# A change to a kernel

A Trainium2 kernel in raw Bass. Each change is traced through the code before it is run; then its result is given, and at the end why.

## The inputs

From the reference program:

~~~python
kernel_name = 'mk_xattn_seq_d1_seqx_r2_0a0028'
~~~

The reference program's inputs, by name, type and shape:

~~~text
x: float32 [16, 512, 512]
ctx_1024: float32 [16, 77, 512]
L0_xattn_Wq: float32 [512, 512]
L0_xattn_bq: float32 [512]
L0_xattn_Wk: float32 [512, 512]
L0_xattn_bk: float32 [512]
L0_xattn_Wv: float32 [512, 512]
L0_xattn_bv: float32 [512]
L0_xattn_Wo: float32 [512, 512]
L0_xattn_bo: float32 [512]
L0_xattn_ln_gamma: float32 [512]
L0_xattn_ln_beta: float32 [512]
~~~

## The kernel

This version passes the check below. Parts that the changes do not touch are left out, as marked.

~~~python
from contextlib import ExitStack
import concourse.bass as bass
from concourse import mybir
F32 = mybir.dt.float32
F32R = mybir.dt.float32r
ALU = mybir.AluOpType
ACT = mybir.ActivationFunctionType
AX_X = mybir.AxisListType.X
P = 128
D = 512
KC = D // P
DK = 32
HC = P // DK
NCH = D // P
HALF = 2 * HC
KP = 3 * DK
PAIR = 2 * NCH
EPS = 1e-5
LAG_SPLIT = -5
LAG_LOAD_X = -6
LAG_SCORE = 3
LAG_PV = 4
LAG_OUT = 8
LAG_NORM = 9
LAG_NORMALIZE = 10
LAG_SCALE = 11
LAG_STORE = 11
WO_SLOTS = (1, 3)
ROWS_SLOT = 5
V_FIRST = 2
V_LATE = 8
# ... lines 32 to 34 left out
    def back(self, lag):
        return Slot(self.u, self.k - lag)
    def over(self, d, plus=0, times=1):
        return self.u * (PAIR // d * times) + (self.k // d + plus) * times
    def valid(self, n):
        return not isinstance(self.u, int) or 0 <= PAIR * self.u + self.k < n
    def is_first(self):
        return isinstance(self.u, int) and PAIR * self.u + self.k == 0
# ... lines 43 to 46 left out
    for _, value in waits:
        if not isinstance(value, int):
            engine.compute_val(value)
    for sem, value in waits:
        at_least(engine, sem, value)
def v_tiles(B, S2):
    late = B * S2 - V_LATE * P
    assert P < late <= V_FIRST * P
    return [(0, P), (P, late - P)] + [(late + P * k, P) for k in range(V_LATE)]
def v_row(i):
    return (i + V_FIRST) % 4
def v_stores(tiles, row):
    return 16 * len([i for i in tiles if v_row(i) == row])
def v_products(nc, keep, bank, cxh, cxl, kc, m):
    wvh, wvl = keep["wvh"], keep["wvl"]
    for n, (x, w) in enumerate(((cxh, wvh), (cxh, wvl), (cxl, wvh))):
        last = nc.tensor.matmul(bank[0:m, :], x, w[:, kc, :],
                                start=(kc == 0 and n == 0), stop=(kc == KC - 1 and n == 2))
    return last
def project_context(nc, a, keep, kh_dram, kl_dram, v_dram, B, S2):
    NK = B * S2
    NT = 3
    N1 = NK - V_LATE * P
    cuts = [0, N1, (N1 + NK) // 2, NK]
    tiles_k = [(c, cuts[i], cuts[i + 1]) for c in range(KC) for i in range(NT)]
    tiles_v = v_tiles(B, S2)[:V_FIRST]
    PK = 2 * NT
    CX = 3
    xt, xh, xl, y, wvh, wvl, bv_row = (keep[n] for n in ("xt", "xh", "xl", "y", "wvh", "wvl", "bv_row"))
    xt_in, xh_ready, xl_ready, v_stored, v_summed, v_out = (
        keep[n] for n in ("xt_in", "xh_ready", "xl_ready", "v_stored", "v_summed", "v_out"))
    with ExitStack() as ctx:
        def sb(name, shape, dt):
            return ctx.enter_context(nc.sbuf_tensor(name, shape, dt))
        def sem(name):
            return ctx.enter_context(nc.semaphore(name))
        cx = sb("cx", [P, CX, NK], F32)
        cx1 = [sb(n, [P, KC, N1], F32R) for n in ("cx1h", "cx1l")]
        cx2 = keep["cx2"]
        w_raw = [sb(f"w_raw{i}", [P, KC, D], F32) for i in range(2)]
        wkh, wkl = sb("wkh", [P, KC, D], F32R), sb("wkl", [P, KC, D], F32R)
        kth, ktl = sb("kth", [P, 2, NK], F32R), sb("ktl", [P, 2, NK], F32R)
        bk_col = sb("bk_col", [P, KC], F32)
        pk = [ctx.enter_context(nc.psum_tensor(f"pk{i}", [P, D], F32)) for i in range(PK)]
        pv = [ctx.enter_context(nc.psum_tensor(f"pvv{i}", [P, D], F32)) for i in range(2)]
        wk_in, cx_in = ([sem(f"{n}_in{i}") for i in range(KC)] for n in ("wk", "cx"))
        biases_in, wv_in, wq_in = (sem(n) for n in ("biases_in", "wv_in", "wq_in"))
        kv_high, kv_low, q_high, q_low = (sem(n) for n in ("kv_high", "kv_low", "wq_high", "wq_low"))
        k_summed, k_high_out, k_low_out = sem("k_summed"), sem("k_high_out"), sem("k_low_out")
        k_stored = [sem(f"k_stored{i}") for i in range(2)]
        sel_ready = sem("sel_ready")
        first = [part for kc in range(KC) for part in (
            (w_raw[0][:, kc, :], wkh[:, kc, :], wkl[:, kc, :]),
            (cx[:, kc % CX, 0:N1], cx1[0][:, kc, :], cx1[1][:, kc, :]),
            (cx[:, kc % CX, N1:NK].rearrange("p (k n) -> p k n", k=V_LATE), cx2[0][:, :, kc, :], cx2[1][:, :, kc, :]))]
        first += [(w_raw[1][:, kc, :], wvh[:, kc, :], wvl[:, kc, :]) for kc in range(KC)]
        second = [(w_raw[0][:, kc, :], keep["wqh"][:, kc, :], keep["wql"][:, kc, :]) for kc in range(KC)]
        with nc.Block() as block:
            @block.sync
            def _(sp):
                def load_xt(n):
                    if n >= 2:
                        sp.wait_ge(xh_ready, n - 1)
                        sp.wait_ge(xl_ready, n - 1)
                    sp.dma_start(xt[:, n % 2, :], a["x_t"][0, P * n:P * (n + 1), :]).then_inc(xt_in[n % 2], 16)
                def by_chunk(w):
                    return w.rearrange("(c p) n -> p c n", p=P)
                for kc in range(KC):
                    sp.dma_start(w_raw[0][:, kc, :], a["Wk"][P * kc:P * (kc + 1), :]).then_inc(wk_in[kc], 16)
                    if kc >= CX:
                        sp.wait_ge(kv_high, 3 * (kc - CX) + 3)
                        sp.wait_ge(kv_low, 3 * (kc - CX) + 3)
                    sp.dma_start(cx[:, kc % CX, :], a["ctx_t"][P * kc:P * (kc + 1), :]).then_inc(cx_in[kc], 16)
                sp.dma_start(bk_col[:], a["bk"]).then_inc(biases_in, 16)
                sp.dma_start(keep["bq_col"][:], a["bq"]).then_inc(keep["bq_in"], 16)
                sp.dma_start(bv_row[:], a["bv"].partition_broadcast(P)).then_inc(biases_in, 16)
                sp.dma_start(w_raw[1][:], by_chunk(a["Wv"])).then_inc(wv_in, 16)
                load_xt(0)
                load_xt(1)
                sp.wait_ge(kv_high, 3 * KC)
                sp.wait_ge(kv_low, 3 * KC)
                sp.dma_start(w_raw[0][:], by_chunk(a["Wq"])).then_inc(wq_in, 16)
                for c in range(KC):
                    sp.wait_ge(k_high_out, NT * (c + 1))
                    sp.wait_ge(k_low_out, NT * (c + 1))
                    for t, dst in ((kth, kh_dram), (ktl, kl_dram)):
                        sp.dma_start(dst[P * c:P * (c + 1), :], t[:, c % 2, :].bitcast(F32)).then_inc(k_stored[c % 2], 16)
                    if c == 1:
                        load_xt(2)
                        load_xt(3)
                for i in range(2):
                    sp.wait_ge(k_stored[i], 16 * KC)
            @block.scalar
            def _(act):
                def high(part, signal):
                    raw, hi, _ = part
                    nc.scalar.copy(hi, raw).then_inc(signal, 1)
                def k_high(i):
                    c, lo, hi = tiles_k[i]
                    act.wait_ge(k_summed, i + 1)
                    if c >= 2:
                        act.wait_ge(k_stored[c % 2], 32)
                    nc.scalar.activation(kth[:, c % 2, lo:hi], pk[i % PK][:, 0:hi - lo], ACT.Identity,
                                         bias=bk_col[:, c:c + 1]).then_inc(k_high_out, 1)
                def x_high(n):
                    act.wait_ge(xt_in[n % 2], 16 * (n // 2 + 1))
                    nc.scalar.copy(xh[:, 0, n, :], xt[:, n % 2, :]).then_inc(xh_ready, 1)
                for kc in range(KC):
                    act.wait_ge(wk_in[kc], 16)
                    high(first[3 * kc], kv_high)
                    act.wait_ge(cx_in[kc], 16)
                    high(first[3 * kc + 1], kv_high)
                    high(first[3 * kc + 2], kv_high)
                act.wait_ge(biases_in, 32)
                for i in range(PK):
                    k_high(i)
                act.wait_ge(wv_in, 16)
                for kc in range(KC):
                    high(first[3 * KC + kc], kv_high)
                x_high(0)
                x_high(1)
                act.wait_ge(wq_in, 16)
                for i in range(PK, 2 * PK):
                    k_high(i)
                    if i - PK < KC:
                        high(second[i - PK], q_high)
                x_high(2)
                x_high(3)
            @block.vector
            def _(dve):
                def low(i):
                    raw, hi, lo = first[i]
                    dve.wait_ge(kv_high, i + 1)
                    nc.vector.tensor_tensor(lo, raw, hi.bitcast(F32), ALU.subtract).then_inc(kv_low, 1)
                def k_low(i):
                    c, lo, hi = tiles_k[i]
                    dve.wait_ge(k_high_out, i + 1)
                    if c >= 2:
                        dve.wait_ge(k_stored[c % 2], 32)
                    nc.vector.scalar_tensor_tensor(
                        out=ktl[:, c % 2, lo:hi], in0=pk[i % PK][:, 0:hi - lo], scalar=bk_col[:, c:c + 1],
                        in1=kth[:, c % 2, lo:hi].bitcast(F32), op0=ALU.add, op1=ALU.subtract).then_inc(k_low_out, 1)
                for i in range(3 * KC):
                    low(i)
                dve.wait_ge(biases_in, 32)
                for i in range(PK):
                    k_low(i)
                for kc in range(KC):
                    low(3 * KC + kc)
                for i in range(PK, 2 * PK):
                    k_low(i)
                for i, (r, n) in enumerate(tiles_v):
                    dve.wait_ge(v_summed, i + 1)
                    nc.vector.tensor_tensor(y[0:n, v_row(i), :], pv[i % 2][0:n, :], bv_row[0:n, :],
                                            ALU.add).then_inc(v_out, 1)
            @block.gpsimd
            def _(pool):
                nc.gpsimd.memset(keep["kb0"][:].bitcast(F32), 0.0).then_inc(keep["kb0_zeroed"], 1)
                nc.gpsimd.memset(keep["minus_half"][:], -0.5)
                sel = keep["sel"]
                nc.gpsimd.memset(sel[:], 0.0).then_inc(sel_ready, 1)
                for b in range(KP // DK):
                    pool.wait_ge(sel_ready, b + 1)
                    nc.gpsimd.affine_select(out=sel[:], in_=sel[:], compare_op=ALU.not_equal, fill=1.0, base=-DK * b,
                                            pattern=[[-1, DK]], channel_multiplier=1).then_inc(sel_ready, 1)
                def x_low(n):
                    pool.wait_ge(xh_ready, n + 1)
                    nc.gpsimd.tensor_tensor(xl[:, 0, n, :], xt[:, n % 2, :], xh[:, 0, n, :].bitcast(F32),
                                            ALU.subtract).then_inc(xl_ready, 1)
                x_low(0)
                x_low(1)
                for i, (raw, hi, lo) in enumerate(second):
                    pool.wait_ge(q_high, i + 1)
                    nc.gpsimd.tensor_tensor(lo, raw, hi.bitcast(F32), ALU.subtract).then_inc(q_low, 1)
                x_low(2)
                x_low(3)
            @block.tensor
            def _(pe):
                def k_products(i, kc):
                    c, lo, hi = tiles_k[i]
                    bank = pk[i % PK][:, 0:hi - lo]
                    if hi <= N1:
                        cxh, cxl = (t[:, kc, :] for t in cx1)
                    else:
                        half = V_LATE // 2
                        k = half * (lo > N1)
                        cxh, cxl = (t[:, k:k + half, kc, :] for t in cx2)
                        bank = bank.rearrange("p (k n) -> p k n", k=half)
                    for n, (w, x) in enumerate(((wkh, cxh), (wkh, cxl), (wkl, cxh))):
                        last = nc.tensor.matmul(bank, w[:, kc, P * c:P * (c + 1)], x,
                                                start=(kc == 0 and n == 0), stop=(kc == KC - 1 and n == 2))
                    if kc == KC - 1:
                        last.then_inc(k_summed, 1)
                for kc in range(KC):
                    for i in range(PK):
                        if i < 2:
                            pe.wait_ge(kv_low, 3 * kc + 2 + i)
                        k_products(i, kc)
                for i in range(PK, 2 * PK):
                    pe.wait_ge(k_low_out, i - PK + 1)
                    for kc in range(KC):
                        k_products(i, kc)
                pe.wait_ge(kv_low, 4 * KC)
                for i, (r, m) in enumerate(tiles_v):
                    if i >= 2:
                        pe.wait_ge(v_out, i - 1)
                    for kc in range(KC):
                        cxh, cxl = (t[:, kc, r:r + m] for t in cx1)
                        last = v_products(nc, keep, pv[i % 2], cxh, cxl, kc, m)
                    last.then_inc(v_summed, 1)
def attend(nc, a, keep, kh_dram, kl_dram, v_dram, out, B, S, S2):
    NG = B * NCH
    QT = S // P
    NM = B * QT
    NS = NM - QT
    assert QT == NCH and B % 2 == 0
    SCALE = float(DK) ** -0.5
    QI = 3 * DK
    KR = QI + 1
    QB = S // DK
    wqh, wql, woh, wol, bq_col = (keep[n] for n in ("wqh", "wql", "woh", "wol", "bq_col"))
    xt, xh, xl, y, sel, minus_half, bv_row = (
        keep[n] for n in ("xt", "xh", "xl", "y", "sel", "minus_half", "bv_row"))
    ch, cl = keep["ch"], keep["cl"]
    xt_in, xh_ready, xl_ready, v_stored, v_summed, v_out = (
        keep[n] for n in ("xt_in", "xh_ready", "xl_ready", "v_stored", "v_summed", "v_out"))
    tiles_v = v_tiles(B, S2)
    VT = len(tiles_v)
# ... lines 275 to 277 left out
    with ExitStack() as ctx:
        def sb(name, shape, dt):
            return ctx.enter_context(nc.sbuf_tensor(name, shape, dt))
        def psum(name):
            return ctx.enter_context(nc.psum_tensor(name, [P, 512], F32))
        def sem(name):
            return ctx.enter_context(nc.semaphore(name))
# ... lines 285 to 287 left out
        kb = [keep["kb0"], sb("kb1", [P, NCH, HC * S2], F32R)]
# ... lines 289 to 291 left out
        part = sb("part", [KP, HC * QB], F32)
        rec = sb("rec", [P, QB], F32)
        rden = sb("rden", [P, S], F32)
        cx = sb("cxt", [P, S], F32)
# ... lines 296 to 303 left out
        kb_in = keep["kb_in"]
# ... lines 305 to 322 left out
        xb_ready, rstd_ready, scaled, y_done, cl_ready, kb1_zeroed, xb_last_ready, wo_low = (
            sem(n) for n in ("xb_ready", "rstd_ready", "scaled", "y_done", "cl_ready", "kb1_zeroed",
                             "xb_last_ready", "wo_low"))
        Z_DMAS, KB_DMAS, KS_DMAS, MX_DMAS = 3 * HC, HC, 3, P // DK
# ... lines 327 to 353 left out
        def run(engine, slot, end=NG + LAG_PV):
# ... lines 355 to 363 left out
        kh_dram, kl_dram = (k.rearrange("d (b k) -> b d k", k=S2) for k in (kh_dram, kl_dram))
        block = ctx.enter_context(nc.Block())
        @block.sync
        def _(sp):
            def load_kb(b):
                i = b.k // NCH % 2
                all_at_least(sp, (a_summed, b.over(NCH, -1, NCH * QT)))
                src = kh_dram[b.over(NCH)]
                for j in range(HC):
                    sp.dma_start(kb[i][DK * j:DK * (j + 1), :, S2 * j:S2 * (j + 1)].bitcast(F32),
                                 src.rearrange("(c j d) k -> j d c k", j=HC, d=DK)[j]).then_inc(kb_in[i], 16)
            def load_ks(b):
                i = b.k // NCH % 2
# ... lines 377 to 388 left out
            def load_xt(n):
                all_at_least(sp, (xh_ready, n.over(1, -1)), (xl_ready, n.over(1, -1)))
                sp.dma_start(xt[:, n.k % 2, :], xt_dram[n.over(1)]).then_inc(xt_in[n.k % 2], 16)
            sp.wait_ge(keep["kb0_zeroed"], 1)
            for j in range(HC):
                sp.dma_start(kb[0][DK * j:DK * (j + 1), :, S2 * j:S2 * (j + 1)].bitcast(F32),
                             kh_dram[0].rearrange("(c j d) k -> j d c k", j=HC, d=DK)[j]).then_inc(kb_in[0], 16)
            for n in range(KC, -LAG_LOAD_X):
                load_xt(Slot(0, n))
            for i in range(V_FIRST):
                r, n = tiles_v[i]
                sp.wait_ge(v_out, i + 1)
                sp.dma_start(v_dram.rearrange("b k d -> (b k) d")[r:r + n, :],
                             y[0:n, v_row(i), :]).then_inc(v_stored[v_row(i)], 16)
            def load_wo(kc):
                if kc >= 2:
                    sp.wait_ge(wo_high, kc - 1)
                    sp.wait_ge(wo_low, kc - 1)
                sp.dma_start(xn[:, kc % 2, :], a["Wo"][P * kc:P * (kc + 1), :]).then_inc(wo_in[kc % 2], 16)
# ... lines 408 to 419 left out
            def slot(g):
                if g.k % 2 == 0 and g.back(2).valid(NG) and not is_last(g.back(1)):
                    load_maxima(g.back(2))
                if g.k % NCH == 0 and g.valid(NG):
                    load_ks(g)
                if g.k % NCH == 2 and g.valid(NG):
                    load_v(g.back(2))
                if g.k % NCH == 1 and g.back(1 - NCH).valid(NG):
                    if g.back(1).is_first():
                        sp.wait_ge(kb1_zeroed, 1)
                    load_kb(g.back(1 - NCH))
                if g.k % 2 == 1 and g.back(1).valid(NG):
                    c = g.back(1)
                    i = c.k // 2 % 2
                    all_at_least(sp, (qh_ready, c.over(1, 2)), (s_summed, c.over(2, -1, HALF)))
                    for part in range(2):
                        load_z(part, i, qh)
                    if is_last(g):
                        load_maxima(c)
                    else:
                        all_at_least(sp, (ql_ready, c.over(1, 2)))
                        load_z(2, i, ql)
                if g.back(LAG_STORE).valid(NS):
                    store(g.back(LAG_STORE))
                if g.back(WO_SLOTS[0] + 1).is_first():
                    load_wo(2)
                    load_wo(3)
# ... lines 447 to 462 left out
        def _(pe):
            def project_q(g, kc):
                i, c = g.k // NCH % 2, g.k % NCH
                if kc == 0:
                    if c == 0:
                        pe.wait_ge(xh_ready, g.over(NCH, 1, KC))
                        pe.wait_ge(xl_ready, g.over(NCH, 1, KC))
                    at_least(pe, ql_ready, g.over(1))
                for n, (w, x) in enumerate(((wqh, xh), (wqh, xl), (wql, xh))):
                    last = nc.tensor.matmul(p_q[:], w[:, kc, P * c:P * (c + 1)], x[:, i, kc, :],
                                            start=(kc == 0 and n == 0), stop=(kc == KC - 1 and n == 2))
                if kc == KC - 1:
                    last.then_inc(q_summed, 1)
            def rowmax_scores(g, t):
                if t == 0:
                    pe.wait_ge(qh_ready, g.over(1, 1))
                    if g.k % NCH == 0:
                        pe.wait_ge(kb_in[g.k // NCH % 2], g.over(PAIR, 1, 16 * KB_DMAS))
                if t < 2:
                    at_least(pe, max_ready, g.over(1, -1, QT) + t + 3)
# ... lines 483 to 553 left out
            def slot(g):
                s, v, o = g.back(LAG_SCORE), g.back(LAG_PV), g.back(LAG_OUT)
                if g.valid(NG):
                    for kc in range(KC):
                        project_q(g, kc)
                if v.valid(NG) and g.valid(NG):
                    values(v)
                    sums(v)
                if s.valid(NG):
                    scores(s, 0)
                    scores(s, 1)
                if not g.valid(NG):
                    values(v)
                for kc in range(KC):
                    if kc == 2 and not g.valid(NG):
                        sums(v)
                    if o.valid(NS):
                        project_out(o, kc)
                    for i in v_in_slot(g):
                        project_v(i, kc)
                    if s.valid(NG) and g.valid(NG) and kc in (1, 2):
                        scores(s, kc + 1)
                    if s.valid(NG) and not g.valid(NG) and kc in (2, 3):
                        scores(s, kc)
                    if g.valid(NG):
                        rowmax_scores(g, kc)
                c = last_batch_chunk(g, LAG_PV + 1)
                if c is not None:
                    project_last(c)
# ... lines 583 to 585 left out
        def _(act):
# ... lines 587 to 627 left out
            def load_xt(n):
                all_at_least(act, (xh_ready, n.over(1, -1)), (xl_ready, n.over(1, -1)))
                act.dma_start(xt[:, n.k % 2, :], xt_dram[n.over(1)]).then_inc(xt_in[n.k % 2], 16)
# ... lines 631 to 642 left out
            def store_v(i):
                r, n = tiles_v[i]
                act.wait_ge(v_out, i + 1)
                act.dma_start(v_dram.rearrange("b k d -> (b k) d")[r:r + n, :],
                             y[0:n, v_row(i), :]).then_inc(v_stored[v_row(i)], 16)
            def split_wo_high(kc):
                act.wait_ge(wo_in[kc % 2], 16 * (kc // 2 + 1))
                nc.scalar.copy(keep["woh"][:, kc, :], xn[:, kc % 2, :]).then_inc(wo_high, 1)
            act.wait_ge(keep["bq_in"], 16)
            def slot(g):
                s, v, m, n = g.back(LAG_SCORE), g.back(LAG_PV), g.back(LAG_NORM), g.back(LAG_SPLIT)
                if g.valid(NG):
                    q_high(g)
                if s.valid(NG):
                    exp(s, 0)
                    exp(s, 1)
                if m.valid(NS):
                    square(m)
                if g.back(LAG_NORM - 2).valid(NS):
                    load_residual(g.back(LAG_NORM - 2))
                if s.valid(NG):
                    exp(s, 2)
                    exp(s, 3)
                if v.valid(NG):
                    ctx_high(v)
                if g.back(LAG_NORMALIZE).valid(NS):
                    normalize(g.back(LAG_NORMALIZE))
                if g.is_first():
                    split_x_high(Slot(0, KC))
                if is_last(g):
                    i = g.k // 2 % 2
                    act.wait_ge(ql_ready, NG)
                    for j in range(HC):
                        act.dma_start(z[DK * 2:DK * 3, i, j, :, :].bitcast(F32),
                                      ql[DK * j:DK * (j + 1), i, :, :].bitcast(F32)).then_inc(z_in[i], 16)
                if n.valid(NG):
                    split_x_high(n)
                if g.back(LAG_LOAD_X).valid(NG):
                    load_xt(g.back(LAG_LOAD_X))
                t = last_tile(g.back(LAG_LOAD_X))
                if t is not None and t < QT - 1:
                    load_last(t)
                if last_tile(g.back(-1)) == 0:
                    load_last(QT - 1)
                for kc in wo_in_slot(g):
                    split_wo_high(kc)
                for i in v_in_slot(g.back(1)):
                    store_v(i)
                if g.back(ROWS_SLOT).is_first():
                    for row, src in ((gamma, "ln_gamma"), (beta, "ln_beta"), (bo, "bo")):
                        act.dma_start(row[:], a[src].partition_broadcast(P)).then_inc(rows_in, 16)
# ... lines 694 to 699 left out
            def normalize_last(t):
                act.wait_ge(nmr_ready, NS - 2 + t + 1)
                nc.scalar.activation(x_last[t], x_last[t], ACT.Identity, bias=nmr[:, t, :],
                                     scale=rstd[:, t, :]).then_inc(normed, 1)
# ... lines 704 to 707 left out
            act.wait_ge(rec_ready, NG)
            nc.scalar.copy(beta_tail[:], beta[:]).then_inc(rows_tail, 1)
            ctx_high(Slot(0, NG - 1))
            square(Slot(0, NS - 1))
# ... lines 712 to 717 left out
        def _(dve):
            nc.vector.memset(nm[:], 0.0).then_inc(const_dve, 1)
            dve.wait_ge(const_dve, 1)
            dve.wait_ge(keep["bq_in"], 16)
            def add_residual(m):
                i = m.k % 4
# ... lines 724 to 726 left out
                if isinstance(m.u, int) and PAIR * m.u + m.k < 4:
                    dve.wait_ge(v_stored[i], v_stores(range(VT), i))
                nc.vector.scalar_tensor_tensor(out=y[:, i, :], in0=p_o[:], scalar=0.0, in1=xn[:, m.k % 2, :],
                                               op0=ALU.add, op1=ALU.add,
# ... lines 731 to 785 left out
            def slot(g):
                v, m = g.back(LAG_PV), g.back(LAG_NORM)
                if m.valid(NS) and not g.valid(NG):
                    add_residual(m)
                if v.valid(NG):
                    sum_keys(v)
                if g.back(LAG_NORMALIZE).valid(NS):
                    minus_mean_over_std(g.back(LAG_NORMALIZE))
                for i in v_in_slot(g.back(1)):
                    add_bv(i)
                if m.valid(NS) and g.valid(NG):
                    add_residual(m)
                if g.valid(NG):
                    q_low(g)
                if v.valid(NG):
                    invert_sums(v)
                    divide(v)
                if m.valid(NS):
                    variance_of_squares(m)
                if g.valid(NG):
                    for t in range(QT):
                        row_maxima(g, t)
                    if g.k % 2 == 1:
                        turn_maxima(g)
# ... lines 810 to 861 left out
        def _(pool):
            nc.gpsimd.memset(kb[1][:].bitcast(F32), 0.0).then_inc(kb1_zeroed, 1)
            pool.wait_ge(kb1_zeroed, 1)
            nc.gpsimd.memset(ks[QI:KR, :, :, :].bitcast(F32), 1.0).then_inc(const_pool, 1)
            pool.wait_ge(const_pool, 1)
            nc.gpsimd.memset(prob[DK * 2:KP, :, :], 0.0).then_inc(const_pool, 1)
            pool.wait_ge(const_pool, 2)
            def split_x_low(n):
                i = n.k // KC % 2
                pool.wait_ge(xh_ready, n.over(1, 1))
                nc.gpsimd.tensor_tensor(xl[:, i, n.k % KC, :], xt[:, n.k % 2, :],
                                        xh[:, i, n.k % KC, :].bitcast(F32), ALU.subtract).then_inc(xl_ready, 1)
# ... lines 874 to 896 left out
            def slot(g):
                v, m, n, b = g.back(LAG_PV), g.back(LAG_NORM), g.back(LAG_SPLIT), g.back(LAG_NORM - 1)
                if g.back(LAG_SCALE).valid(NS):
                    scale(g.back(LAG_SCALE))
                    shift(g.back(LAG_SCALE))
                if b.valid(NS):
                    add_bo(b)
                if v.valid(NG):
                    ctx_low(v)
                if m.valid(NS):
                    inverse_std(m)
                if g.is_first():
                    split_x_low(Slot(0, KC))
                if n.valid(NG):
                    split_x_low(n)
                t = last_tile(g.back(LAG_SPLIT + 1))
                if t is not None and t < QT - 1:
                    add_bo_last(t)
                if last_tile(g) == 0:
                    add_bo_last(QT - 1)
                for kc in wo_in_slot(g):
                    pool.wait_ge(wo_high, kc + 1)
                    nc.gpsimd.tensor_tensor(keep["wol"][:, kc, :], xn[:, kc % 2, :],
                                            keep["woh"][:, kc, :].bitcast(F32), ALU.subtract).then_inc(wo_low, 1)
# ... lines 921 to 945 left out
def xattn(nc, a, out):
    B, S, _ = a["x"].shape
    S2 = a["ctx_t"].shape[1] // B
    kh_dram = nc.dram_tensor("k_high", (D, B * S2), F32, kind="Internal").ap()
    kl_dram = nc.dram_tensor("k_low", (D, B * S2), F32, kind="Internal").ap()
    v_dram = nc.dram_tensor("v_all", (B, S2, D), F32, kind="Internal").ap()
    with ExitStack() as ctx:
        keep = {n: ctx.enter_context(nc.sbuf_tensor(n, [P, KC, D], F32R)) for n in ("wqh", "wql", "wvh", "wvl", "woh", "wol")}
        for n, shape, dt in (("bq_col", [P, KC], F32),
# ... lines 955 to 961 left out
            keep[n] = ctx.enter_context(nc.sbuf_tensor(n, shape, dt))
        n2, part = V_LATE * P, 2 * KC * S
        assert KC * n2 <= part
        for n in ("ch", "cl"):
            buffer = ctx.enter_context(nc.sbuf_tensor(n, [P, part], F32R))
# ... lines 967 to 969 left out
        for n in ("bq_in", "xh_ready", "xl_ready", "kb0_zeroed", "v_summed", "v_out"):
            keep[n] = ctx.enter_context(nc.semaphore(n))
        for n, count in (("xt_in", 2), ("v_stored", 4), ("kb_in", 2)):
            keep[n] = [ctx.enter_context(nc.semaphore(f"{n}{i}")) for i in range(count)]
        project_context(nc, a, keep, kh_dram, kl_dram, v_dram.rearrange("b k d -> (b k) d"), B, S2)
        attend(nc, a, keep, kh_dram, kl_dram, v_dram, out, B, S, S2)
def kernel(**inputs):
    import numpy as np
    import concourse.bacc as bacc
    from concourse.bass_utils import run_bass_kernel_spmd
    x = np.ascontiguousarray(inputs["x"])
    context = np.asarray(inputs["ctx_1024"])
    w = {n: np.asarray(inputs[f"L0_xattn_{n}"])
         for n in ("Wq", "bq", "Wk", "bk", "Wv", "bv", "Wo", "bo", "ln_gamma", "ln_beta")}
    arrays = {"x": x, "x_t": np.ascontiguousarray(x.transpose(0, 2, 1)),
              "ctx_t": np.ascontiguousarray(context.reshape(-1, D).T)}
    for n, v in w.items():
        arrays[n] = np.ascontiguousarray(v.reshape(KC, P).T if n in ("bq", "bk") else v)
    nc = bacc.Bacc("TRN2", target_bir_lowering=False, num_devices=1, dynamic_dma_scratch_size=2048)
    a = {n: nc.dram_tensor(f"in_{n}", v.shape, mybir.dt.from_np(v.dtype), kind="ExternalInput").ap()
         for n, v in arrays.items()}
    out = nc.dram_tensor("out_0_dram", x.shape, F32, kind="ExternalOutput").ap()
    xattn(nc, a, out)
    r = run_bass_kernel_spmd(nc, [{f"in_{n}": v for n, v in arrays.items()}], core_ids=[0])
    return r.results[0]["out_0_dram"]
~~~

## The check

Each version is built for the chip and then run in the instruction-level simulator with its race detector on. The run must end, and the outputs must be finite and agree with the reference within bounds. A version can fail by a data race, a semaphore race, a deadlock, NaN or inf, wrong values, a read of memory that it has not written, or a refusal by the build. The simulator fills memory that was never written with NaN and refuses most reads of bytes that still belong to an earlier tile.

## Change 1, to the kernel above

~~~diff
--- before.py
+++ after.py
@@ -63,7 +63,7 @@
         last = nc.tensor.matmul(bank[0:m, :], x, w[:, kc, :],
                                 start=(kc == 0 and n == 0), stop=(kc == KC - 1 and n == 2))
     return last
-def project_context(nc, a, keep, kh_dram, kl_dram, v_dram, B, S2):
+def project_context(nc, block, a, keep, kh_dram, kl_dram, v_dram, B, S2):
     NK = B * S2
     NT = 3
     N1 = NK - V_LATE * P
@@ -73,13 +73,14 @@
     PK = 2 * NT
     CX = 3
     xt, xh, xl, y, wvh, wvl, bv_row = (keep[n] for n in ("xt", "xh", "xl", "y", "wvh", "wvl", "bv_row"))
-    xt_in, xh_ready, xl_ready, v_stored, v_summed, v_out = (
-        keep[n] for n in ("xt_in", "xh_ready", "xl_ready", "v_stored", "v_summed", "v_out"))
+    xt_in, xh_ready, xl_ready, v_stored, v_summed, v_out, k_stored, k_low_out, wq_low = (
+        keep[n] for n in ("xt_in", "xh_ready", "xl_ready", "v_stored", "v_summed", "v_out",
+                          "k_stored", "k_low_out", "wq_low"))
     with ExitStack() as ctx:
         def sb(name, shape, dt):
             return ctx.enter_context(nc.sbuf_tensor(name, shape, dt))
         def sem(name):
-            return ctx.enter_context(nc.semaphore(name))
+            return keep["stack"].enter_context(nc.semaphore(name))
         cx = sb("cx", [P, CX, NK], F32)
         cx1 = [sb(n, [P, KC, N1], F32R) for n in ("cx1h", "cx1l")]
         cx2 = keep["cx2"]
@@ -91,9 +92,8 @@
         pv = [ctx.enter_context(nc.psum_tensor(f"pvv{i}", [P, D], F32)) for i in range(2)]
         wk_in, cx_in = ([sem(f"{n}_in{i}") for i in range(KC)] for n in ("wk", "cx"))
         biases_in, wv_in, wq_in = (sem(n) for n in ("biases_in", "wv_in", "wq_in"))
-        kv_high, kv_low, q_high, q_low = (sem(n) for n in ("kv_high", "kv_low", "wq_high", "wq_low"))
-        k_summed, k_high_out, k_low_out = sem("k_summed"), sem("k_high_out"), sem("k_low_out")
-        k_stored = [sem(f"k_stored{i}") for i in range(2)]
+        kv_high, kv_low, wq_high = (sem(n) for n in ("kv_high", "kv_low", "wq_high"))
+        k_summed, k_high_out = sem("k_summed"), sem("k_high_out")
         sel_ready = sem("sel_ready")
         first = [part for kc in range(KC) for part in (
             (w_raw[0][:, kc, :], wkh[:, kc, :], wkl[:, kc, :]),
@@ -101,160 +101,159 @@
             (cx[:, kc % CX, N1:NK].rearrange("p (k n) -> p k n", k=V_LATE), cx2[0][:, :, kc, :], cx2[1][:, :, kc, :]))]
         first += [(w_raw[1][:, kc, :], wvh[:, kc, :], wvl[:, kc, :]) for kc in range(KC)]
         second = [(w_raw[0][:, kc, :], keep["wqh"][:, kc, :], keep["wql"][:, kc, :]) for kc in range(KC)]
-        with nc.Block() as block:
-            @block.sync
-            def _(sp):
-                def load_xt(n):
-                    if n >= 2:
-                        sp.wait_ge(xh_ready, n - 1)
-                        sp.wait_ge(xl_ready, n - 1)
-                    sp.dma_start(xt[:, n % 2, :], a["x_t"][0, P * n:P * (n + 1), :]).then_inc(xt_in[n % 2], 16)
-                def by_chunk(w):
-                    return w.rearrange("(c p) n -> p c n", p=P)
+        @block.sync
+        def _(sp):
+            def load_xt(n):
+                if n >= 2:
+                    sp.wait_ge(xh_ready, n - 1)
+                    sp.wait_ge(xl_ready, n - 1)
+                sp.dma_start(xt[:, n % 2, :], a["x_t"][0, P * n:P * (n + 1), :]).then_inc(xt_in[n % 2], 16)
+            def by_chunk(w):
+                return w.rearrange("(c p) n -> p c n", p=P)
+            for kc in range(KC):
+                sp.dma_start(w_raw[0][:, kc, :], a["Wk"][P * kc:P * (kc + 1), :]).then_inc(wk_in[kc], 16)
+                if kc >= CX:
+                    sp.wait_ge(kv_high, 3 * (kc - CX) + 3)
+                    sp.wait_ge(kv_low, 3 * (kc - CX) + 3)
+                sp.dma_start(cx[:, kc % CX, :], a["ctx_t"][P * kc:P * (kc + 1), :]).then_inc(cx_in[kc], 16)
+            sp.dma_start(bk_col[:], a["bk"]).then_inc(biases_in, 16)
+            sp.dma_start(keep["bq_col"][:], a["bq"]).then_inc(keep["bq_in"], 16)
+            sp.dma_start(bv_row[:], a["bv"].partition_broadcast(P)).then_inc(biases_in, 16)
+            sp.dma_start(w_raw[1][:], by_chunk(a["Wv"])).then_inc(wv_in, 16)
+            load_xt(0)
+            load_xt(1)
+            sp.wait_ge(kv_high, 3 * KC)
+            sp.wait_ge(kv_low, 3 * KC)
+            sp.dma_start(w_raw[0][:], by_chunk(a["Wq"])).then_inc(wq_in, 16)
+            for c in range(KC):
+                sp.wait_ge(k_high_out, NT * (c + 1))
+                sp.wait_ge(k_low_out, NT * (c + 1))
+                for t, dst in ((kth, kh_dram), (ktl, kl_dram)):
+                    sp.dma_start(dst[P * c:P * (c + 1), :], t[:, c % 2, :].bitcast(F32)).then_inc(k_stored[c % 2], 16)
+                if c == 1:
+                    load_xt(2)
+                    load_xt(3)
+            for i in range(2):
+                sp.wait_ge(k_stored[i], 16 * KC)
+        @block.scalar
+        def _(act):
+            def high(part, signal):
+                raw, hi, _ = part
+                nc.scalar.copy(hi, raw).then_inc(signal, 1)
+            def k_high(i):
+                c, lo, hi = tiles_k[i]
+                act.wait_ge(k_summed, i + 1)
+                if c >= 2:
+                    act.wait_ge(k_stored[c % 2], 32)
+                nc.scalar.activation(kth[:, c % 2, lo:hi], pk[i % PK][:, 0:hi - lo], ACT.Identity,
+                                     bias=bk_col[:, c:c + 1]).then_inc(k_high_out, 1)
+            def x_high(n):
+                act.wait_ge(xt_in[n % 2], 16 * (n // 2 + 1))
+                nc.scalar.copy(xh[:, 0, n, :], xt[:, n % 2, :]).then_inc(xh_ready, 1)
+            for kc in range(KC):
+                act.wait_ge(wk_in[kc], 16)
+                high(first[3 * kc], kv_high)
+                act.wait_ge(cx_in[kc], 16)
+                high(first[3 * kc + 1], kv_high)
+                high(first[3 * kc + 2], kv_high)
+            act.wait_ge(biases_in, 32)
+            for i in range(PK):
+                k_high(i)
+            act.wait_ge(wv_in, 16)
+            for kc in range(KC):
+                high(first[3 * KC + kc], kv_high)
+            x_high(0)
+            x_high(1)
+            act.wait_ge(wq_in, 16)
+            for i in range(PK, 2 * PK):
+                k_high(i)
+                if i - PK < KC:
+                    high(second[i - PK], wq_high)
+            x_high(2)
+            x_high(3)
+        @block.vector
+        def _(dve):
+            def low(i):
+                raw, hi, lo = first[i]
+                dve.wait_ge(kv_high, i + 1)
+                nc.vector.tensor_tensor(lo, raw, hi.bitcast(F32), ALU.subtract).then_inc(kv_low, 1)
+            def k_low(i):
+                c, lo, hi = tiles_k[i]
+                dve.wait_ge(k_high_out, i + 1)
+                if c >= 2:
+                    dve.wait_ge(k_stored[c % 2], 32)
+                nc.vector.scalar_tensor_tensor(
+                    out=ktl[:, c % 2, lo:hi], in0=pk[i % PK][:, 0:hi - lo], scalar=bk_col[:, c:c + 1],
+                    in1=kth[:, c % 2, lo:hi].bitcast(F32), op0=ALU.add, op1=ALU.subtract).then_inc(k_low_out, 1)
+            for i in range(3 * KC):
+                low(i)
+            dve.wait_ge(biases_in, 32)
+            for i in range(PK):
+                k_low(i)
+            for kc in range(KC):
+                low(3 * KC + kc)
+            for i in range(PK, 2 * PK):
+                k_low(i)
+            for i, (r, n) in enumerate(tiles_v):
+                dve.wait_ge(v_summed, i + 1)
+                nc.vector.tensor_tensor(y[0:n, v_row(i), :], pv[i % 2][0:n, :], bv_row[0:n, :],
+                                        ALU.add).then_inc(v_out, 1)
+        @block.gpsimd
+        def _(pool):
+            nc.gpsimd.memset(keep["kb0"][:].bitcast(F32), 0.0).then_inc(keep["kb0_zeroed"], 1)
+            nc.gpsimd.memset(keep["minus_half"][:], -0.5)
+            sel = keep["sel"]
+            nc.gpsimd.memset(sel[:], 0.0).then_inc(sel_ready, 1)
+            for b in range(KP // DK):
+                pool.wait_ge(sel_ready, b + 1)
+                nc.gpsimd.affine_select(out=sel[:], in_=sel[:], compare_op=ALU.not_equal, fill=1.0, base=-DK * b,
+                                        pattern=[[-1, DK]], channel_multiplier=1).then_inc(sel_ready, 1)
+            def x_low(n):
+                pool.wait_ge(xh_ready, n + 1)
+                nc.gpsimd.tensor_tensor(xl[:, 0, n, :], xt[:, n % 2, :], xh[:, 0, n, :].bitcast(F32),
+                                        ALU.subtract).then_inc(xl_ready, 1)
+            x_low(0)
+            x_low(1)
+            for i, (raw, hi, lo) in enumerate(second):
+                pool.wait_ge(wq_high, i + 1)
+                nc.gpsimd.tensor_tensor(lo, raw, hi.bitcast(F32), ALU.subtract).then_inc(wq_low, 1)
+            x_low(2)
+            x_low(3)
+        @block.tensor
+        def _(pe):
+            def k_products(i, kc):
+                c, lo, hi = tiles_k[i]
+                bank = pk[i % PK][:, 0:hi - lo]
+                if hi <= N1:
+                    cxh, cxl = (t[:, kc, :] for t in cx1)
+                else:
+                    half = V_LATE // 2
+                    k = half * (lo > N1)
+                    cxh, cxl = (t[:, k:k + half, kc, :] for t in cx2)
+                    bank = bank.rearrange("p (k n) -> p k n", k=half)
+                for n, (w, x) in enumerate(((wkh, cxh), (wkh, cxl), (wkl, cxh))):
+                    last = nc.tensor.matmul(bank, w[:, kc, P * c:P * (c + 1)], x,
+                                            start=(kc == 0 and n == 0), stop=(kc == KC - 1 and n == 2))
+                if kc == KC - 1:
+                    last.then_inc(k_summed, 1)
+            for kc in range(KC):
+                for i in range(PK):
+                    if i < 2:
+                        pe.wait_ge(kv_low, 3 * kc + 2 + i)
+                    k_products(i, kc)
+            for i in range(PK, 2 * PK):
+                pe.wait_ge(k_low_out, i - PK + 1)
                 for kc in range(KC):
-                    sp.dma_start(w_raw[0][:, kc, :], a["Wk"][P * kc:P * (kc + 1), :]).then_inc(wk_in[kc], 16)
-                    if kc >= CX:
-                        sp.wait_ge(kv_high, 3 * (kc - CX) + 3)
-                        sp.wait_ge(kv_low, 3 * (kc - CX) + 3)
-                    sp.dma_start(cx[:, kc % CX, :], a["ctx_t"][P * kc:P * (kc + 1), :]).then_inc(cx_in[kc], 16)
-                sp.dma_start(bk_col[:], a["bk"]).then_inc(biases_in, 16)
-                sp.dma_start(keep["bq_col"][:], a["bq"]).then_inc(keep["bq_in"], 16)
-                sp.dma_start(bv_row[:], a["bv"].partition_broadcast(P)).then_inc(biases_in, 16)
-                sp.dma_start(w_raw[1][:], by_chunk(a["Wv"])).then_inc(wv_in, 16)
-                load_xt(0)
-                load_xt(1)
-                sp.wait_ge(kv_high, 3 * KC)
-                sp.wait_ge(kv_low, 3 * KC)
-                sp.dma_start(w_raw[0][:], by_chunk(a["Wq"])).then_inc(wq_in, 16)
-                for c in range(KC):
-                    sp.wait_ge(k_high_out, NT * (c + 1))
-                    sp.wait_ge(k_low_out, NT * (c + 1))
-                    for t, dst in ((kth, kh_dram), (ktl, kl_dram)):
-                        sp.dma_start(dst[P * c:P * (c + 1), :], t[:, c % 2, :].bitcast(F32)).then_inc(k_stored[c % 2], 16)
-                    if c == 1:
-                        load_xt(2)
-                        load_xt(3)
-                for i in range(2):
-                    sp.wait_ge(k_stored[i], 16 * KC)
-            @block.scalar
-            def _(act):
-                def high(part, signal):
-                    raw, hi, _ = part
-                    nc.scalar.copy(hi, raw).then_inc(signal, 1)
-                def k_high(i):
-                    c, lo, hi = tiles_k[i]
-                    act.wait_ge(k_summed, i + 1)
-                    if c >= 2:
-                        act.wait_ge(k_stored[c % 2], 32)
-                    nc.scalar.activation(kth[:, c % 2, lo:hi], pk[i % PK][:, 0:hi - lo], ACT.Identity,
-                                         bias=bk_col[:, c:c + 1]).then_inc(k_high_out, 1)
-                def x_high(n):
-                    act.wait_ge(xt_in[n % 2], 16 * (n // 2 + 1))
-                    nc.scalar.copy(xh[:, 0, n, :], xt[:, n % 2, :]).then_inc(xh_ready, 1)
+                    k_products(i, kc)
+            pe.wait_ge(kv_low, 4 * KC)
+            for i, (r, m) in enumerate(tiles_v):
+                if i >= 2:
+                    pe.wait_ge(v_out, i - 1)
                 for kc in range(KC):
-                    act.wait_ge(wk_in[kc], 16)
-                    high(first[3 * kc], kv_high)
-                    act.wait_ge(cx_in[kc], 16)
-                    high(first[3 * kc + 1], kv_high)
-                    high(first[3 * kc + 2], kv_high)
-                act.wait_ge(biases_in, 32)
-                for i in range(PK):
-                    k_high(i)
-                act.wait_ge(wv_in, 16)
-                for kc in range(KC):
-                    high(first[3 * KC + kc], kv_high)
-                x_high(0)
-                x_high(1)
-                act.wait_ge(wq_in, 16)
-                for i in range(PK, 2 * PK):
-                    k_high(i)
-                    if i - PK < KC:
-                        high(second[i - PK], q_high)
-                x_high(2)
-                x_high(3)
-            @block.vector
-            def _(dve):
-                def low(i):
-                    raw, hi, lo = first[i]
-                    dve.wait_ge(kv_high, i + 1)
-                    nc.vector.tensor_tensor(lo, raw, hi.bitcast(F32), ALU.subtract).then_inc(kv_low, 1)
-                def k_low(i):
-                    c, lo, hi = tiles_k[i]
-                    dve.wait_ge(k_high_out, i + 1)
-                    if c >= 2:
-                        dve.wait_ge(k_stored[c % 2], 32)
-                    nc.vector.scalar_tensor_tensor(
-                        out=ktl[:, c % 2, lo:hi], in0=pk[i % PK][:, 0:hi - lo], scalar=bk_col[:, c:c + 1],
-                        in1=kth[:, c % 2, lo:hi].bitcast(F32), op0=ALU.add, op1=ALU.subtract).then_inc(k_low_out, 1)
-                for i in range(3 * KC):
-                    low(i)
-                dve.wait_ge(biases_in, 32)
-                for i in range(PK):
-                    k_low(i)
-                for kc in range(KC):
-                    low(3 * KC + kc)
-                for i in range(PK, 2 * PK):
-                    k_low(i)
-                for i, (r, n) in enumerate(tiles_v):
-                    dve.wait_ge(v_summed, i + 1)
-                    nc.vector.tensor_tensor(y[0:n, v_row(i), :], pv[i % 2][0:n, :], bv_row[0:n, :],
-                                            ALU.add).then_inc(v_out, 1)
-            @block.gpsimd
-            def _(pool):
-                nc.gpsimd.memset(keep["kb0"][:].bitcast(F32), 0.0).then_inc(keep["kb0_zeroed"], 1)
-                nc.gpsimd.memset(keep["minus_half"][:], -0.5)
-                sel = keep["sel"]
-                nc.gpsimd.memset(sel[:], 0.0).then_inc(sel_ready, 1)
-                for b in range(KP // DK):
-                    pool.wait_ge(sel_ready, b + 1)
-                    nc.gpsimd.affine_select(out=sel[:], in_=sel[:], compare_op=ALU.not_equal, fill=1.0, base=-DK * b,
-                                            pattern=[[-1, DK]], channel_multiplier=1).then_inc(sel_ready, 1)
-                def x_low(n):
-                    pool.wait_ge(xh_ready, n + 1)
-                    nc.gpsimd.tensor_tensor(xl[:, 0, n, :], xt[:, n % 2, :], xh[:, 0, n, :].bitcast(F32),
-                                            ALU.subtract).then_inc(xl_ready, 1)
-                x_low(0)
-                x_low(1)
-                for i, (raw, hi, lo) in enumerate(second):
-                    pool.wait_ge(q_high, i + 1)
-                    nc.gpsimd.tensor_tensor(lo, raw, hi.bitcast(F32), ALU.subtract).then_inc(q_low, 1)
-                x_low(2)
-                x_low(3)
-            @block.tensor
-            def _(pe):
-                def k_products(i, kc):
-                    c, lo, hi = tiles_k[i]
-                    bank = pk[i % PK][:, 0:hi - lo]
-                    if hi <= N1:
-                        cxh, cxl = (t[:, kc, :] for t in cx1)
-                    else:
-                        half = V_LATE // 2
-                        k = half * (lo > N1)
-                        cxh, cxl = (t[:, k:k + half, kc, :] for t in cx2)
-                        bank = bank.rearrange("p (k n) -> p k n", k=half)
-                    for n, (w, x) in enumerate(((wkh, cxh), (wkh, cxl), (wkl, cxh))):
-                        last = nc.tensor.matmul(bank, w[:, kc, P * c:P * (c + 1)], x,
-                                                start=(kc == 0 and n == 0), stop=(kc == KC - 1 and n == 2))
-                    if kc == KC - 1:
-                        last.then_inc(k_summed, 1)
-                for kc in range(KC):
-                    for i in range(PK):
-                        if i < 2:
-                            pe.wait_ge(kv_low, 3 * kc + 2 + i)
-                        k_products(i, kc)
-                for i in range(PK, 2 * PK):
-                    pe.wait_ge(k_low_out, i - PK + 1)
-                    for kc in range(KC):
-                        k_products(i, kc)
-                pe.wait_ge(kv_low, 4 * KC)
-                for i, (r, m) in enumerate(tiles_v):
-                    if i >= 2:
-                        pe.wait_ge(v_out, i - 1)
-                    for kc in range(KC):
-                        cxh, cxl = (t[:, kc, r:r + m] for t in cx1)
-                        last = v_products(nc, keep, pv[i % 2], cxh, cxl, kc, m)
-                    last.then_inc(v_summed, 1)
-def attend(nc, a, keep, kh_dram, kl_dram, v_dram, out, B, S, S2):
+                    cxh, cxl = (t[:, kc, r:r + m] for t in cx1)
+                    last = v_products(nc, keep, pv[i % 2], cxh, cxl, kc, m)
+                last.then_inc(v_summed, 1)
+def attend(nc, block, a, keep, kh_dram, kl_dram, v_dram, out, B, S, S2):
     NG = B * NCH
     QT = S // P
     NM = B * QT
@@ -268,8 +267,9 @@
     xt, xh, xl, y, sel, minus_half, bv_row = (
         keep[n] for n in ("xt", "xh", "xl", "y", "sel", "minus_half", "bv_row"))
     ch, cl = keep["ch"], keep["cl"]
-    xt_in, xh_ready, xl_ready, v_stored, v_summed, v_out = (
-        keep[n] for n in ("xt_in", "xh_ready", "xl_ready", "v_stored", "v_summed", "v_out"))
+    xt_in, xh_ready, xl_ready, v_stored, v_summed, v_out, k_stored, k_low_out, wq_low = (
+        keep[n] for n in ("xt_in", "xh_ready", "xl_ready", "v_stored", "v_summed", "v_out",
+                          "k_stored", "k_low_out", "wq_low"))
     tiles_v = v_tiles(B, S2)
     VT = len(tiles_v)
     xt_dram = a["x_t"].rearrange("b (c p) s -> (b c) p s", p=P)
@@ -362,7 +362,11 @@
             for k in range(PAIR * loop_to, end):
                 slot(Slot(k // PAIR, k % PAIR))
         kh_dram, kl_dram = (k.rearrange("d (b k) -> b d k", k=S2) for k in (kh_dram, kl_dram))
-        block = ctx.enter_context(nc.Block())
+        def context_done(engine):
+            for i in range(2):
+                engine.wait_ge(k_stored[i], 16 * KC)
+            engine.wait_ge(wq_low, KC)
+            engine.wait_ge(v_out, V_FIRST)
         @block.sync
         def _(sp):
             def load_kb(b):
@@ -400,6 +404,7 @@
                 sp.wait_ge(v_out, i + 1)
                 sp.dma_start(v_dram.rearrange("b k d -> (b k) d")[r:r + n, :],
                              y[0:n, v_row(i), :]).then_inc(v_stored[v_row(i)], 16)
+            context_done(sp)
             def load_wo(kc):
                 if kc >= 2:
                     sp.wait_ge(wo_high, kc - 1)
@@ -464,6 +469,9 @@
             def project_q(g, kc):
                 i, c = g.k // NCH % 2, g.k % NCH
                 if kc == 0:
+                    if g.is_first():
+                        pe.wait_ge(wq_low, KC)
+                        pe.wait_ge(k_low_out, 6 * KC // 2)
                     if c == 0:
                         pe.wait_ge(xh_ready, g.over(NCH, 1, KC))
                         pe.wait_ge(xl_ready, g.over(NCH, 1, KC))
@@ -475,6 +483,8 @@
                     last.then_inc(q_summed, 1)
             def rowmax_scores(g, t):
                 if t == 0:
+                    if g.is_first():
+                        pe.wait_ge(v_out, V_FIRST)
                     pe.wait_ge(qh_ready, g.over(1, 1))
                     if g.k % NCH == 0:
                         pe.wait_ge(kb_in[g.k // NCH % 2], g.over(PAIR, 1, 16 * KB_DMAS))
@@ -649,6 +659,7 @@
                 act.wait_ge(wo_in[kc % 2], 16 * (kc // 2 + 1))
                 nc.scalar.copy(keep["woh"][:, kc, :], xn[:, kc % 2, :]).then_inc(wo_high, 1)
             act.wait_ge(keep["bq_in"], 16)
+            context_done(act)
             def slot(g):
                 s, v, m, n = g.back(LAG_SCORE), g.back(LAG_PV), g.back(LAG_NORM), g.back(LAG_SPLIT)
                 if g.valid(NG):
@@ -716,6 +727,7 @@
             normalize_last(0)
         @block.vector
         def _(dve):
+            context_done(dve)
             nc.vector.memset(nm[:], 0.0).then_inc(const_dve, 1)
             dve.wait_ge(const_dve, 1)
             dve.wait_ge(keep["bq_in"], 16)
@@ -860,6 +872,7 @@
             divide_shift(NS + 3, 4)
         @block.gpsimd
         def _(pool):
+            context_done(pool)
             nc.gpsimd.memset(kb[1][:].bitcast(F32), 0.0).then_inc(kb1_zeroed, 1)
             pool.wait_ge(kb1_zeroed, 1)
             nc.gpsimd.memset(ks[QI:KR, :, :, :].bitcast(F32), 1.0).then_inc(const_pool, 1)
@@ -967,12 +980,14 @@
             keep[n] = buffer[:].rearrange("p (b c s) -> p b c s", b=2, c=KC)
             late = buffer[:, part - KC * n2:part]
             keep.setdefault("cx2", []).append(late.rearrange("p (k c n) -> p k c n", k=V_LATE, c=KC))
-        for n in ("bq_in", "xh_ready", "xl_ready", "kb0_zeroed", "v_summed", "v_out"):
+        for n in ("bq_in", "xh_ready", "xl_ready", "kb0_zeroed", "v_summed", "v_out", "k_low_out", "wq_low"):
             keep[n] = ctx.enter_context(nc.semaphore(n))
-        for n, count in (("xt_in", 2), ("v_stored", 4), ("kb_in", 2)):
+        for n, count in (("xt_in", 2), ("v_stored", 4), ("kb_in", 2), ("k_stored", 2)):
             keep[n] = [ctx.enter_context(nc.semaphore(f"{n}{i}")) for i in range(count)]
-        project_context(nc, a, keep, kh_dram, kl_dram, v_dram.rearrange("b k d -> (b k) d"), B, S2)
-        attend(nc, a, keep, kh_dram, kl_dram, v_dram, out, B, S, S2)
+        keep["stack"] = ctx
+        block = ctx.enter_context(nc.Block())
+        project_context(nc, block, a, keep, kh_dram, kl_dram, v_dram.rearrange("b k d -> (b k) d"), B, S2)
+        attend(nc, block, a, keep, kh_dram, kl_dram, v_dram, out, B, S, S2)
 def kernel(**inputs):
     import numpy as np
     import concourse.bacc as bacc
~~~

### Trace

1. The hunks in order.
 - `project_context` takes `block`; `k_stored`, `k_low_out` and `wq_low` come from `keep`; its `sem()` enters `keep["stack"]`, so those semaphores live to the end.
 - `q_high`/`q_low` become `wq_high`/`wq_low`; the five engine bodies lose one indent and the inner `with nc.Block()`.
 - `attend` takes `block`, adds `context_done(engine)`, and opens no block of its own.
 - `context_done` is called on sync (after the V stores), scalar (after `bq_in`), vector and gpsimd (first).
 - PE gets `wq_low >= KC`, `k_low_out >= 12` before the first `project_q`, and `v_out >= 2` before the first `rowmax_scores`.
 - `xattn` creates the shared semaphores and one block.

2. What goes away is the end of the first block, which separated the phases for all engines. Every SBUF tensor and PSUM bank of the inner `ExitStack` is still given back and reused by `attend`: `cx`, `cx1`, `w_raw`, `wkh`, `wkl`, `kth`, `ktl`, `bk_col`, `pk0..5`, `pvv0..1`. Each must be shown dead before an `attend` write.

3. Can the new counts be reached? `k_stored[c % 2]` gets two stores for each of c = 0..3, so each index gets 2 * 2 * 16 = 64 = `16 * KC`. `wq_low` gets one increment per entry of `second`, 4 = `KC`. `v_out` gets 2 from `tiles_v`. `k_low_out` gets 6 + 6 = 12, and `6 * KC // 2` is 12. All are exact or later exceeded (`v_out`).

4. Does `context_done` cover the SBUF readers? `kth`/`ktl` are read by the stores, complete at 64 on both semaphores; the Trainium skill's DMA page says that only the full count means that all data landed. SP issued them after `k_high_out` and `k_low_out`, so `bk_col` is done too. `wkh` and `wkl` are last read by PE before the V products and `cx1` in them; `v_out` 2 follows `v_summed` 2 on the in-order matmuls. `w_raw[1]`, `cx` and their low parts end with `kv_low`, for which PE waits (`4 * KC`) before V. `w_raw[0]` is last read by Pool, which then increments `wq_low`. That is every inner tensor.

5. Who can write before `context_done`? SP issues `kb[0]` loads, `xt` loads 4 and 5, and V stores. `kb[0]` is `keep["kb0"]`; `xt` and `y` are from `keep`, so none of them sits in the reused region. `kh_dram[0]` is read after SP's own wait for both `k_stored` at 64, still present at the end of its first body. The zero fill is ordered by `kb0_zeroed`.

6. Can `xt` be overwritten early? Load 4 goes to `xt[:, 0]` and waits `n.over(1, -1)` = 3 on `xh_ready` and `xl_ready`, after split 2. Load 5 waits 4, after split 3. `xt_in[0]` then goes 16, 32, 48, with load 4 issued only after `x_high(2)` has passed its wait for 32. ACT's first load, n = 6, waits 5. No increment can meet the wrong wait.

7. ACT and Pool may pass their waits while another engine still splits x. Those pieces write `xh[:, 0, 2..3]` and `xl[:, 0, 2..3]`, persistent; the first `attend` split is `Slot(0, 4)`, half 1. PE waits `xh_ready` and `xl_ready` for 4 before reading half 0. Disjoint or ordered.

8. `sel` and `minus_half` were published by the old block end; the last `sel_ready` increment has no waiter, and the `minus_half` memset has no increment of its own. Is there a race? Both precede the four `wq_low` subtractions on Pool. The Trainium skill's GPSIMD page says that each core starts the next instruction after finishing its own share, and that an instruction completes when all eight cores are done; so the fourth `wq_low` completing implies that the earlier Pool writes completed on every core. PE waits `wq_low >= 4` in the first `project_q`; the other four engines wait in `context_done`. That closes both, on Pool itself too.

9. Other data once published by the barrier. `wqh` is written by ACT, signalled by `wq_high`, waited by Pool, then `wq_low` reaches PE. `bq_col` has `bq_in` waits on ACT and DVE. `bv_row` was waited for by DVE itself at `biases_in` 32. `wvh`/`wvl` and late `cx2` were waited for by PE at `kv_low` 16. DRAM `k_low` and `k_high` read by SP follow `k_stored`. `v_dram` from the first tiles is signalled by `v_stored`; the `load_v` lines are left out and unchanged.

10. PSUM. For the six `pk` banks, the last reader is DVE's `k_low(11)`, itself after ACT's `k_high(11)`; `k_low_out >= 12` frees them before the first `p_q` matmul. The `pvv` banks are read by DVE until `v_out` 2, and the wait that the change gives PE for that stands at the first `rowmax_scores`. Is `p_q`, or the output of a slot-0 `project_v`, in a `pvv` bank? The allocation order, `v_in_slot` and `project_v` are left out, so this cannot be settled; the split waits fit `p_q` in a former `pk` bank. ACT and DVE touch PSUM only after `context_done`. No printed line shows a collision.

11. Is there a cycle? SP's extra wait for `wq_low` needs ACT's `wq_high`, which needs `wq_in`, issued by SP earlier. ACT's k halves 6 to 11 need PE, which needs `k_low_out` from DVE; both precede any new wait. `k_stored` needs only SP's earlier issues. `v_out` needs PE V products and DVE. PE's wait for `kb_in` is fed by loads issued before SP's `context_done`. In `project_q`, `ql_ready` wants 0 on the first trip. No cycle.

12. Build matters. Every engine is decorated twice on one block; the printed lines do not show how the block treats this, beyond the second body being meant to follow the first. About 17 semaphores stay alive longer, against the 256 on the core in the Trainium skill's overview, of which some are reserved, and the printed names do not clash. SBUF use is unchanged, as the inner tensors still leave with their stack.

13. Weighing: the SBUF reuse is closed by `context_done`, the unsignalled Pool constants by `wq_low >= KC`, the counts are exact and no cycle appears. The riskiest new access is PE's first `p_q` write, closed by `k_low_out >= 12` if that bank was a `pk` bank; the remaining doubt is that placement and the double registration. The forecast is that the version passes.

Verdict before the run: it passes the check (chance of passing: 77 in 100).

### Result

The version passed the check.

## Why change 1 passed

A near version failed with a data race:

~~~text
RaceCondition: Single-core race (core 0)
WRITE(kb1) without proper synchronization with prior op READ(kth) which is DVE instruction #25, but this WRITE is only synchronized with DVE instructions through #18.
Prior Instruction I-221 : DVE TensorScalarPtr wait:S[k_stored0]>=32 out=[dt.float32r@ktl_set+720:[[2464, 128], [1, 512]]] in=[dt.float32@pk2_set:[[512, 128], [1, 512]], dt.float32@bk_col_set+2:[[4, 128], [1, 1]], dt.float32@kth_set+720:[[2464, 128], [1, 512]]] op0=AluOpType.add reverse0=False op1=AluOpType.subtract reverse1=False apply_transpose=False is_tensor_scalar_addr=False is_scalar_tensor_tensor=True is_tensor_tensor_scan=False negate_second_output=False  update:S[k_low_out]++1
[cut]
~~~

From that version to this one (the hunks that bear on the fault; 3 others are left out):

~~~diff
--- before.py
+++ after.py
@@ -74,6 +74,7 @@
     CX = 3
     xt, xh, xl, y, wvh, wvl, bv_row = (keep[n] for n in ("xt", "xh", "xl", "y", "wvh", "wvl", "bv_row"))
-    xt_in, xh_ready, xl_ready, v_stored, v_summed, v_out = (
-        keep[n] for n in ("xt_in", "xh_ready", "xl_ready", "v_stored", "v_summed", "v_out"))
+    xt_in, xh_ready, xl_ready, v_stored, v_summed, v_out, k_stored, k_low_out, wq_low = (
+        keep[n] for n in ("xt_in", "xh_ready", "xl_ready", "v_stored", "v_summed", "v_out",
+                          "k_stored", "k_low_out", "wq_low"))
     with ExitStack() as ctx:
         def sb(name, shape, dt):
@@ -92,7 +93,6 @@
         wk_in, cx_in = ([sem(f"{n}_in{i}") for i in range(KC)] for n in ("wk", "cx"))
         biases_in, wv_in, wq_in = (sem(n) for n in ("biases_in", "wv_in", "wq_in"))
-        kv_high, kv_low, q_high, q_low = (sem(n) for n in ("kv_high", "kv_low", "wq_high", "wq_low"))
-        k_summed, k_high_out, k_low_out = sem("k_summed"), sem("k_high_out"), sem("k_low_out")
-        k_stored = [sem(f"k_stored{i}") for i in range(2)]
+        kv_high, kv_low, wq_high = (sem(n) for n in ("kv_high", "kv_low", "wq_high"))
+        k_summed, k_high_out = sem("k_summed"), sem("k_high_out")
         sel_ready = sem("sel_ready")
         first = [part for kc in range(KC) for part in (
@@ -362,4 +363,9 @@
                 slot(Slot(k // PAIR, k % PAIR))
         kh_dram, kl_dram = (k.rearrange("d (b k) -> b d k", k=S2) for k in (kh_dram, kl_dram))
+        def context_done(engine):
+            for i in range(2):
+                engine.wait_ge(k_stored[i], 16 * KC)
+            engine.wait_ge(wq_low, KC)
+            engine.wait_ge(v_out, V_FIRST)
         @block.sync
         def _(sp):
@@ -399,4 +405,5 @@
                 sp.dma_start(v_dram.rearrange("b k d -> (b k) d")[r:r + n, :],
                              y[0:n, v_row(i), :]).then_inc(v_stored[v_row(i)], 16)
+            context_done(sp)
             def load_wo(kc):
                 if kc >= 2:
@@ -463,4 +470,7 @@
                 i, c = g.k // NCH % 2, g.k % NCH
                 if kc == 0:
+                    if g.is_first():
+                        pe.wait_ge(wq_low, KC)
+                        pe.wait_ge(k_low_out, 6 * KC // 2)
                     if c == 0:
                         pe.wait_ge(xh_ready, g.over(NCH, 1, KC))
@@ -474,4 +484,6 @@
             def rowmax_scores(g, t):
                 if t == 0:
+                    if g.is_first():
+                        pe.wait_ge(v_out, V_FIRST)
                     pe.wait_ge(qh_ready, g.over(1, 1))
                     if g.k % NCH == 0:
@@ -648,4 +660,5 @@
                 nc.scalar.copy(keep["woh"][:, kc, :], xn[:, kc % 2, :]).then_inc(wo_high, 1)
             act.wait_ge(keep["bq_in"], 16)
+            context_done(act)
             def slot(g):
                 s, v, m, n = g.back(LAG_SCORE), g.back(LAG_PV), g.back(LAG_NORM), g.back(LAG_SPLIT)
@@ -715,4 +728,5 @@
         @block.vector
         def _(dve):
+            context_done(dve)
             nc.vector.memset(nm[:], 0.0).then_inc(const_dve, 1)
             dve.wait_ge(const_dve, 1)
@@ -859,4 +873,5 @@
         @block.gpsimd
         def _(pool):
+            context_done(pool)
             nc.gpsimd.memset(kb[1][:].bitcast(F32), 0.0).then_inc(kb1_zeroed, 1)
             pool.wait_ge(kb1_zeroed, 1)
@@ -966,7 +981,7 @@
             late = buffer[:, part - KC * n2:part]
             keep.setdefault("cx2", []).append(late.rearrange("p (k c n) -> p k c n", k=V_LATE, c=KC))
-        for n in ("bq_in", "xh_ready", "xl_ready", "kb0_zeroed", "v_summed", "v_out"):
+        for n in ("bq_in", "xh_ready", "xl_ready", "kb0_zeroed", "v_summed", "v_out", "k_low_out", "wq_low"):
             keep[n] = ctx.enter_context(nc.semaphore(n))
-        for n, count in (("xt_in", 2), ("v_stored", 4), ("kb_in", 2)):
+        for n, count in (("xt_in", 2), ("v_stored", 4), ("kb_in", 2), ("k_stored", 2)):
             keep[n] = [ctx.enter_context(nc.semaphore(f"{n}{i}")) for i in range(count)]
         keep["stack"] = ctx
~~~

With the inner block's end gone, the likeliest break is `attend` writing into bytes that `project_context` gave back while an engine still reads them. The near version shows this. Pool's `WRITE(kb1)`, the zero fill of `kb[1]`, met DVE instruction #25, a `scalar_tensor_tensor` that reads `kth` and ends in `S[k_low_out]++1`; the write was ordered only through DVE #18. In that version Pool's second body began with the memset and no wait.

Here `context_done(pool)` stands before the memset. It waits for `k_stored[i]` at `16 * KC` = 64 on both indices. SP issues those stores only after `sp.wait_ge(k_low_out, NT * (c + 1))`, so 64 on both follows all twelve `k_low` reads of `kth`. The waits `wq_low` 4 and `v_out` 2 cover `w_raw[0]` and the operands of the V products. ACT, DVE and SP get the same call; PE gets `k_low_out` 12, `wq_low` 4 and `v_out` 2 instead.

The deciding rule comes from the message: a write over reused bytes must be synchronized with the prior reader on the other engine. In the kernel before the change, the inner `nc.Block()` and its end separated the two phases.

The trace in hindsight. The forecast was right. Step 4 decided it, with step 2's list of returned tensors. Two details are to be corrected, and neither touches the forecast. Step 7 says that Pool too may pass its waits while another engine still splits x, but Pool's `x_low(3)` waits for `xh_ready` 4 before `context_done(pool)`, so ACT's splits are done by then; the case stands for ACT, which may pass while Pool still writes `xl`. Step 12's count of about 17 semaphores leaves out the two `k_stored`, `k_low_out` and `wq_low`, which also live longer now: 21.

Step 3's counts stand: 2 * 2 * 16 = 64 per `k_stored` index, 6 + 6 = 12 for `k_low_out`, 4 for `wq_low`, 2 for `v_out`. Step 7's claim that the first later split is `Slot(0, 4)` matches `split_x_high(Slot(0, KC))`.

Step 10 left open whether a slot-0 PE output falls in a `pvv` bank, because the allocation and `project_v` are left out; step 12 left open two bodies per engine on one block. The pass settles both for the simulator only; no chip run is shown. Step 8's closing through `wq_low` rests on completion over all eight cores and agrees with the pass.

To carry over. When two phases are merged into one block, list each tensor and bank that the first phase gives back, and check that every engine's first write into the second phase's tensors follows a wait, drain or barrier that implies the last reader and writer there on each other engine and, off TensorE, on its own engine too, Pool's opening memsets included.
